# A change to a kernel

A Trainium2 kernel in raw Bass. Each change is traced through the code before it is run; then its result is given, and at the end why.

## The inputs

From the reference program:

~~~python
kernel_name = 'mk_metaformer_d1_conv_nchw256_r2_adef15'
~~~

The reference program's inputs, by name, type and shape:

~~~text
x: float32 [16, 128, 32, 32]
L0_conv_W_qkv: float32 [384, 128]
L0_conv_W_out: float32 [128, 128]
L0_conv_b_out: float32 [128]
L0_conv_g_norm: float32 [128]
L0_conv_g_out: float32 [128]
L0_ffn_gate_w: float32 [128, 8]
L0_ffn_gate_b: float32 [8]
L0_ffn_W1: float32 [8, 128, 256]
L0_ffn_b1: float32 [8, 256]
L0_ffn_W2: float32 [8, 256, 128]
L0_ffn_b2: float32 [8, 128]
~~~

## The kernel

This version passes the check below. Parts that the changes do not touch are left out, as marked.

~~~python
from contextlib import ExitStack
import concourse.bass as bass
from concourse import mybir
ALU = mybir.AluOpType
ACT = mybir.ActivationFunctionType
X_AXIS = mybir.AxisListType.X
F32 = mybir.dt.float32
BF16 = mybir.dt.bfloat16
I32 = mybir.dt.int32
P = 128
BATCH, CH, TOK = 16, 128, 1024
TILES = TOK // P
HALF = TOK // 2
HT = HALF // P
HEADS, HEAD_DIM = 4, 32
EXPERTS, HIDDEN = 8, 256
KT = HIDDEN // P
LN_C_EPS, LN_T_EPS, RMS_EPS = 1e-6, 1e-5, 1e-12
GROUPS = (2,) * 8
MAX_GROUP = max(GROUPS)
FIRST = tuple(sum(GROUPS[:g]) for g in range(len(GROUPS)))
ROWS = 256
SUB = ROWS // P
BLOCKS = tuple(2 * TOK * size // ROWS + EXPERTS - 1 for size in GROUPS)
BLOCK0 = tuple(sum(BLOCKS[:g]) for g in range(len(GROUPS)))
MAX_BLOCKS, ALL_BLOCKS = max(BLOCKS), sum(BLOCKS)
MOST = MAX_GROUP * TOK // ROWS
CAP = MAX_GROUP * TOK + ROWS
REGION = EXPERTS * CAP + (EXPERTS - 1) * ROWS
WROW = 2 * HIDDEN + KT + CH + 2
B1_COL, B2_COL = 2 * HIDDEN, 2 * HIDDEN + KT
Q_COL, K_COL, V_COL = EXPERTS, EXPERTS + P, EXPERTS + 2 * P
QKV = V_COL + P
WIDE = P + EXPERTS
F_TILES = ((0, 1, 2), (3, 4, 5), (6, 7))
RING = 6
VALUES = 4
OUT_BUFS = 2
X1_RING, XF_RING, BACK_RING, YG_RING, OUT_RING = 8, 2, 3, 16, 4
PERIOD = 42
PACE = tuple((0.6, 0.6, 0.6, 0.8)[n] if n < 4 else 1.0 for n in range(BATCH))
START = tuple(int(4 * sum(PERIOD * PACE[m] for m in range(n))) / 4 for n in range(BATCH))
PE_SLOT = {"X0": 0.5, "X1": 2.25, "Q0": 15, "Q1": 16.25, "Q2": 17, "Q3": 19, "Q4": 20.25, "Q5": 21.5, "Q6": 22.25,
           "Q7": 23, "KT": 27, "KB": 30.75, "C": 37, "T0": 39, "CT": 40.75, "T1": 41.25, "M": 43.75, "F0": 46, "F1": 46.75,
           "F2": 48, "count": 86}
BANK_OF = {"X0": 2, "X1": 3, "Q0": 3, "Q1": 0, "Q2": 1, "Q3": 2, "Q4": 3, "Q5": 0, "Q6": 1, "Q7": 2, "KT": 0, "KB": 1,
           "C": 0, "T0": 1, "T1": 3, "CT": 0, "M": 0, "F0": 0, "F1": 1, "F2": 2, "count": 1, "Y0": 2, "Y1": 3}
ACT_SLOT = {"x_tok0": 1, "x_tok1": 3.75, "qkv": 15.75, "exp_q": 34, "exp_k": 34.25, "q_ch0": 40.75, "ctx_t": 41.75,
            "q_ch1": 42.25, "square0": 46.75, "square1": 48.5, "square2": 49, "exp": 76.5}
DVE_SLOT = {"bn1_0": 4.75, "bn1_1": 5.75, "stats1": 5.75, "inverse": 11.5, "gx": 24.25, "k_part": 24, "q_max": 26.75,
            "q_shift": 28, "k_max": 29, "k_shift": 31.5, "q_sum": 36, "q_norm": 36.75, "ctx": 39.75, "mix": 45.5,
            "norm0": 54, "norm1": 55, "norm2": 56, "x1": 58, "bn2_0": 59.5, "bn2_1": 60.75, "stats2": 62.25,
            "logits": 67, "scores": 72.25, "xf0": 77.75, "xf1": 79.25, "pick": 83, "place": 87.5, "table": 89}
POOL_SLOT = {"r1": 8.25, "rms": 51, "r2": 64.25, "send": 91}
SEND_STEP = FETCH_STEP = 1.25
LOAD_X = -12
UP, DOWN = 5.25, 10.5
XT, GELU, TAKE_Y = 1, 1.5, 1.5
BLOCK_AFTER, FETCH_AFTER, FETCH_PHASE = 3, 13, 28
SCALE, ADD, JOIN = 4, 6, 8.25
def at(n, slot):
    return START[n] + round(4 * PACE[n] * slot) / 4
def group_of(n):
    return max(g for g in range(len(GROUPS)) if FIRST[g] <= n)
def group_of_block(q):
    return max(g for g in range(len(GROUPS)) if BLOCK0[g] <= q)
def start_slot(g):
    last = FIRST[g] + GROUPS[g] - 1
    ready = at(last, POOL_SLOT["send"]) + 2 * TILES * SEND_STEP + BLOCK_AFTER
    return ready if g == 0 else max(ready, start_slot(g - 1) + PERIOD * GROUPS[g - 1])
def block_slot(q):
    g = group_of_block(q)
    return start_slot(g) + int(4 * PERIOD * GROUPS[g] * (q - BLOCK0[g]) / BLOCKS[g]) / 4
def fetch_slot(n):
    g = group_of(n)
    done = start_slot(g) + PERIOD * GROUPS[g] + FETCH_AFTER
    phase = START[BATCH - 1] + FETCH_PHASE
    turn = phase + PERIOD * -((phase - done) // PERIOD)
    if n > FIRST[g]:
        return fetch_slot(n - 1) + PERIOD
    return turn if g == 0 else max(turn, fetch_slot(n - 1) + PERIOD)
BLOCK_SLOT = [block_slot(q) for q in range(ALL_BLOCKS)]
FETCH_SLOT = [[fetch_slot(n) + FETCH_STEP * i for i in range(2 * TILES)] for n in range(BATCH)]
ADD_SLOT = [[FETCH_SLOT[n][2 * HT * (h + 1) - 1] + ADD for h in range(2)] for n in range(BATCH)]
JOIN_SLOT = [[FETCH_SLOT[n][2 * HT * (h + 1) - 1] + JOIN for h in range(2)] for n in range(BATCH)]
END = max(FETCH_SLOT[BATCH - 1]) + 40
def bank_order():
    names = list(PE_SLOT) + ["Y0", "Y1"]
    uses = [(at(n, PE_SLOT[name]), n, names.index(name), name) for n in range(BATCH) for name in PE_SLOT]
    uses += [(JOIN_SLOT[n][h], n, names.index(f"Y{h}"), f"Y{h}") for n in range(BATCH) for h in range(2)]
    return [(n, name) for _, n, _, name in sorted(uses)]
def wait(eng, sem, value):
    if value > 0:
        eng.wait_ge(sem, value)
def uses_before(q, r):
    return (q - r + RING - 1) // RING
def build(nc, x, w_qkv, w_out, b_out, g_norm, g_out, gate_w, gate_b, w1, b1, w2, b2, out):
    x_dram = x.rearrange("b c h w -> (b c) (h w)")
    out_dram = out.rearrange("b c h w -> (b c) (h w)")
    rows_in = [nc.dram_tensor(f"rows_in{i}", [REGION, CH], F32, kind="Internal").ap() for i in range(2)]
    rows_out = [nc.dram_tensor(f"rows_out{i}", [MAX_BLOCKS * ROWS, CH], F32, kind="Internal").ap() for i in range(OUT_BUFS)]
    experts = nc.dram_tensor("experts", [EXPERTS * P, WROW], F32, kind="Internal").ap()
    with ExitStack() as ctx:
        def sb(name, shape, dt=F32):
            return ctx.enter_context(nc.sbuf_tensor(name, shape, dt))
        def sem(name):
            return ctx.enter_context(nc.semaphore(name))
        ab = ctx.enter_context(nc.psum_tensor("ab", [P, 4, HALF], F32))
        h_ps = ctx.enter_context(nc.psum_tensor("h_ps", [P, 2, HALF], F32))
        t_ps = ctx.enter_context(nc.psum_tensor("t_ps", [P, HALF], F32))
        y_ps = ctx.enter_context(nc.psum_tensor("y_ps", [P, HALF], F32))
# ... lines 112 to 172 left out
        r2 = sb("r2", [P, TILES])
        xf_tok = sb("xf_tok", [P, XF_RING, TILES, CH])
        gate = sb("gate", [P, 6, TILES, EXPERTS])
        gate_stat = sb("gate_stat", [P, 6, TILES])
# ... lines 177 to 197 left out
        yb = sb("yb", [P, RING, SUB, CH])
        y_rows = sb("y_rows", [P, YG_RING, 2, CH])
        out_sb = sb("out_sb", [P, OUT_RING, HALF])
        s_load_qkv, s_load_small, s_experts = sem("load_qkv"), sem("load_small"), sem("experts_in_dram")
        s_spare = sem("spare_rows_zeroed")
        s_const, s_ident, s_before = sem("const_done"), sem("ident_done"), sem("before_done")
        s_index = sem("index_consts")
        s_fold = sem("gate_folded")
        s_wqkv, s_wtr, s_wready = sem("wqkv_centered"), sem("weights_transposed"), sem("weights_ready")
        s_x_in = [sem("x_in0"), sem("x_in1")]
        s_x_tr, s_x_tok = sem("x_transposed"), sem("x_tok_done")
        s_st1, s_r1 = sem("stats1_step"), sem("r1_done")
        s_qkv_mm, s_qkv = sem("qkv_product"), sem("qkv_scaled")
        s_q_max, s_k_part = sem("q_max"), sem("k_part_max")
        s_inverse, s_gate_x, s_logits = sem("inverse_done"), sem("gate_x_done"), sem("logits_step")
        s_q_sub, s_k_sub = sem("q_shifted"), sem("k_shifted")
        s_kt_mm, s_k_max, s_kb_mm = sem("k_max_transposed"), sem("k_max_step"), sem("k_max_spread")
        s_exp_q, s_exp_k = sem("exp_q_done"), sem("exp_k_done")
        s_q_sum, s_q_norm = sem("q_sum_step"), sem("q_normalised")
        s_c_mm, s_ctx = sem("context"), sem("context_step")
        s_ct_mm, s_ctx_t = sem("context_transposed"), sem("context_t_done")
        s_m_mm, s_mix = sem("mix_product"), sem("mix_done")
        s_q_tr, s_q_ch = sem("q_transposed"), sem("q_ch_done")
        s_fin, s_ss = sem("attention_out"), sem("square_sum")
        s_rms, s_y, s_x1 = sem("rms_step"), sem("normed_out"), sem("x1_done")
        s_st2, s_r2, s_xf = sem("stats2_step"), sem("r2_done"), sem("xf_done")
        s_gate, s_gate_exp = sem("gate_step"), sem("gate_exp")
        s_count, s_place, s_plan = sem("rows_counted"), sem("place_step"), sem("plan_step")
        s_back = sem("row_back_done")
        s_sent = [sem(f"rows_sent{i}") for i in range(4)]
        s_zeroed = sem("tail_rows_zeroed")
        s_xb = [sem(f"block_in{r}") for r in range(RING)]
        s_wb = [sem(f"weights_in{r}") for r in range(RING)]
        s_bt, s_xt = sem("block_transposed"), sem("xt_done")
        s_up, s_gelu, s_down = sem("up_done"), sem("gelu_done"), sem("down_done")
        s_yb = sem("block_out_done")
        s_stored = [sem(f"block_stored{r}") for r in range(RING)]
        s_fetched = [sem(f"rows_fetched{r}") for r in range(YG_RING)]
        s_scaled, s_half, s_added = sem("rows_weighted"), sem("first_share_added"), sem("both_shares_added")
        s_join, s_out_sb = sem("out_transposed"), sem("out_half_done")
        s_out = [sem(f"out_stored{r}") for r in range(OUT_RING)]
        ST1, ST2, GATE, PLACE, PLAN = 5, 7, 15, 5, 17
        WREADY = 6
        POOL_CONSTS = 6 + EXPERTS
        READ_OUT = {"X0": (s_x_tok, 2, 1), "X1": (s_x_tok, 2, 2), "KT": (s_k_max, 2, 1), "KB": (s_k_sub, 1, 1),
                    "C": (s_ctx, 2, 2), "CT": (s_ctx_t, 1, 1), "M": (s_mix, 1, 1), "T0": (s_q_ch, 2, 1),
                    "T1": (s_q_ch, 2, 2), "F0": (s_y, 3, 1), "F1": (s_y, 3, 2), "F2": (s_y, 3, 3),
                    "count": (s_place, PLACE, 2), "Y0": (s_out_sb, 2, 1), "Y1": (s_out_sb, 2, 2)}
        READ_OUT.update({f"Q{t}": (s_qkv, TILES, t + 1) for t in range(TILES)})
        order = bank_order()
        last_read = {}
        for i, (n, name) in enumerate(order):
            last_read[n, name] = None, 0
            for m, other in reversed(order[:i]):
                if BANK_OF[other] == BANK_OF[name]:
                    s, per, k = READ_OUT[other]
                    last_read[n, name] = s, m * per + k
                    break
        def all_stored(eng, blocks):
            for r in range(RING):
                eng.wait_ge(s_stored[r], 16 * uses_before(blocks, r))
        def ticks():
            first = int(at(0, LOAD_X) * 4)
            for tick in range(first, int(END * 4)):
                yield tick / 4
        block = ctx.enter_context(nc.Block())
        @block.sync
        def _(sp):
            def load_x(n):
                wait(sp, s_qkv_mm, (n - 1) * TILES)
                sp.dma_start(x_sb[:, n % 2, :], x_dram[n * P:(n + 1) * P, :]).then_inc(s_x_in[n % 2], 16)
            def values(at, count, top):
                _, got = nc.values_load_multi_w_load_instructions(
                    at, engines=[mybir.EngineType.SP], min_val=0, max_val=top,
                    skip_runtime_bounds_check_because="rows and experts are counted on the chip and clamped there")
                return got
            def zero_tails(p):
                sp.wait_ge(s_plan, PLAN * (p + 1))
                wait(sp, s_bt, BLOCK0[p - 1] if p > 0 else 0)
                first = 2 * MAX_BLOCKS
                for row in values(plan[0:1, p % 2, first:first + EXPERTS], EXPERTS, EXPERTS * CAP - ROWS):
                    sp.dma_start(rows_in[p % 2][bass.ds(row, ROWS), :].rearrange("(p s) c -> p (s c)", s=SUB),
                                 zeros[:, :]).then_inc(s_zeroed, 16)
            def load_block(q, rows):
                p = group_of_block(q)
                j, r = q - BLOCK0[p], q % RING
                if j == 0:
                    for n in range(FIRST[p], FIRST[p] + GROUPS[p]):
                        sp.wait_ge(s_sent[n % 4], 256 * (n // 4 + 1))
                    sp.wait_ge(s_zeroed, 16 * EXPERTS * (p + 1))
                if q == 0:
                    sp.wait_ge(s_experts, 16 * 5)
                    sp.wait_ge(s_spare, 16 * 2 * (EXPERTS - 1))
                if j % VALUES == 0:
                    some = min(VALUES, BLOCKS[p] - j)
                    rows[0] = values(plan[0:1, p % 2, j:j + some], some, REGION - ROWS)
                    rows[1] = values(plan[0:1, p % 2, MAX_BLOCKS + j:MAX_BLOCKS + j + some], some, (EXPERTS - 1) * P)
                wait(sp, s_bt, q - RING + 1)
                sp.dma_start(xb[:, r, :, :].rearrange("p s c -> p (s c)"),
                             rows_in[p % 2][bass.ds(rows[0][j % VALUES], ROWS), :].rearrange("(p s) c -> p (s c)", s=SUB)
                             ).then_inc(s_xb[r], 16)
                wait(sp, s_yb, q - RING + 1)
                sp.dma_start(wb[:, r, 0:B2_COL + CH],
                             experts[bass.ds(rows[1][j % VALUES], P), 0:B2_COL + CH]).then_inc(s_wb[r], 16)
            def store_block(q):
                p = group_of_block(q)
                j, r = q - BLOCK0[p], q % RING
                if j == 0 and p >= OUT_BUFS:
                    wait(sp, s_added, 2 * FIRST[p - OUT_BUFS + 1])
                sp.wait_ge(s_yb, q + 1)
                sp.dma_start(rows_out[p % OUT_BUFS][j * ROWS:(j + 1) * ROWS, :].rearrange("(p s) c -> p (s c)", s=SUB),
                             yb[:, r, :, :].rearrange("p s c -> p (s c)")).then_inc(s_stored[r], 16)
            def store_out(n, h):
                half = 2 * n + h
                sp.wait_ge(s_out_sb, half + 1)
                sp.dma_start(out_dram[n * P:(n + 1) * P, h * HALF:(h + 1) * HALF],
                             out_sb[:, half % OUT_RING, :]).then_inc(s_out[half % OUT_RING], 16)
            def load_experts():
                for k in range(KT):
                    sp.dma_start(wide[:, :, HIDDEN + k * CH:HIDDEN + (k + 1) * CH],
                                 w2[:, k * P:(k + 1) * P, :]).then_inc(s_experts, 16)
                sp.dma_start(wide[:, :, 0:HIDDEN], w1).then_inc(s_experts, 16)
                sp.dma_start(wide[:, :, B2_COL:B2_COL + CH],
                             b2.unsqueeze(1).broadcast_to((EXPERTS, P, CH))).then_inc(s_experts, 16)
                sp.wait_ge(s_wready, WREADY)
                sp.dma_start(wide[:, :, B1_COL:B2_COL].rearrange("e p k -> p e k"),
                             b1_t[:, :].rearrange("p (e k) -> p e k", k=KT)).then_inc(s_experts, 16)
                sp.wait_ge(s_const, POOL_CONSTS)
                for i in range(2):
                    for j in range(EXPERTS - 1):
                        spare = rows_in[i][EXPERTS * CAP + j * ROWS:EXPERTS * CAP + (j + 1) * ROWS, :]
                        sp.dma_start(spare.rearrange("(p s) c -> p (s c)", s=SUB), zeros[:, :]).then_inc(s_spare, 16)
            wide = experts.rearrange("(e p) w -> e p w", p=P)
            load_x(0)
            sp.dma_start(wqkv_raw[:, :, :], w_qkv.rearrange("(j o) c -> o j c", j=3)).then_inc(s_load_qkv, 16)
            sp.dma_start(g_norm_bc[:, :], g_norm.partition_broadcast(P)).then_inc(s_load_qkv, 16)
            load_x(1)
            load_experts()
            rows = {}
            for g in ticks():
                for n in range(2, BATCH):
                    if g == at(n, LOAD_X):
                        load_x(n)
# ... lines 341 to 343 left out
                for q in range(ALL_BLOCKS):
                    if g == BLOCK_SLOT[q] - 5:
                        load_block(q, rows)
                    if g == BLOCK_SLOT[q] + DOWN + 4:
                        store_block(q)
                for n in range(BATCH):
                    for h in range(2):
                        if g == JOIN_SLOT[n][h] + 3:
                            store_out(n, h)
            for r in range(OUT_RING):
                sp.wait_ge(s_out[r], 16 * (2 * BATCH // OUT_RING))
        @block.gpsimd
        def _(pool):
# ... lines 357 to 375 left out
                      channel_multiplier=0).then_inc(s_index, 1)
            pool.iota(block_i[:, :], pattern=[[1, MAX_BLOCKS]], base=0, channel_multiplier=0).then_inc(s_index, 1)
            def power(n, g):
                if g == at(n, POOL_SLOT["r1"]):
                    wait(pool, s_qkv, n * TILES)
                    pool.wait_ge(s_st1, n * ST1 + ST1)
                    pool.tensor_tensor(r1[:, :], st1[:, 4, :], minus_half[:, :], ALU.pow).then_inc(s_r1, 1)
                if g == at(n, POOL_SLOT["rms"]):
                    wait(pool, s_y, n * 3)
                    pool.wait_ge(s_ss, (n + 1) * TILES)
                    pool.tensor_tensor(ss[:, 1, :], ss[:, 0, :], rms_eps[:, :], ALU.add).then_inc(s_rms, 1)
                    pool.wait_ge(s_rms, n * 2 + 1)
                    pool.tensor_tensor(r_rms[:, :], ss[:, 1, :], minus_half[:, :], ALU.pow).then_inc(s_rms, 1)
                if g == at(n, POOL_SLOT["r2"]):
                    wait(pool, s_xf, n * 2)
                    pool.wait_ge(s_st2, n * ST2 + ST2)
                    pool.tensor_tensor(r2[:, :], st2[:, 3, :], minus_half[:, :], ALU.pow).then_inc(s_r2, 1)
            def send(n, i):
                t, k = i // 2, i % 2
                if i == 0:
                    pool.wait_ge(s_xf, n * 2 + 2)
                    pool.wait_ge(s_place, PLACE * (n + 1))
                    g = group_of(n)
                    wait(pool, s_bt, BLOCK0[g - 1] if g > 0 else 0)
                pool.indirect_dma_start(
                    out=rows_in[group_of(n) % 2],
                    out_offset=bass.IndirectOffsetOnAxis(ap=row_of[:, n % X1_RING, k, t:t + 1], axis=0),
                    in_=xf_tok[:, n % XF_RING, t, :], in_offset=None).then_inc(s_sent[n % 4], 16)
            def fetch(n, i):
                t, k, p = i // 2, i % 2, group_of(n)
                r = (n * TILES + t) % YG_RING
                if i == 0:
                    pool.wait_ge(s_back, p + 1)
                    all_stored(pool, BLOCK0[p] + BLOCKS[p])
                if k == 0 and t % HT == 0:
                    wait(pool, s_added, n * 2 + t // HT + 1 - YG_RING // HT)
                pool.indirect_dma_start(
                    out=y_rows[:, r, k, :], out_offset=None, in_=rows_out[p % OUT_BUFS][0:BLOCKS[p] * ROWS, :],
                    in_offset=bass.IndirectOffsetOnAxis(
                        ap=row_back[:, p % BACK_RING, n - FIRST[p], k, t:t + 1], axis=0)
                ).then_inc(s_fetched[r], 16)
            pool.wait_ge(s_const, POOL_CONSTS)
            for g in ticks():
                for n in range(BATCH):
                    power(n, g)
                    for i in range(2 * TILES):
                        if g == at(n, POOL_SLOT["send"]) + SEND_STEP * i:
                            send(n, i)
                        if g == FETCH_SLOT[n][i]:
                            fetch(n, i)
        @block.scalar
        def _(act):
            act.dma_start(w_out_raw[:, :], w_out).then_inc(s_load_small, 16)
            act.dma_start(g_out_bc[:, :], g_out.partition_broadcast(P)).then_inc(s_load_small, 16)
            act.dma_start(b_out_bc[:, 0:P], b_out.partition_broadcast(P)).then_inc(s_load_small, 16)
            act.dma_start(gate_b_bc[:, :], gate_b.partition_broadcast(P)).then_inc(s_load_small, 16)
            act.dma_start(gate_w_sb[:, :], gate_w).then_inc(s_load_small, 16)
            act.dma_start(g_out_col[:, :], g_out.unsqueeze(1)).then_inc(s_load_small, 16)
            act.dma_start(b_out_col[:, :], b_out.unsqueeze(1)).then_inc(s_load_small, 16)
            act.dma_start(b1_raw[:, :], b1.rearrange("e (k p) -> (e k) p", p=P)).then_inc(s_load_small, 16)
            def attention(n, g):
                for h in [h for h in range(2) if g == at(n, ACT_SLOT[f"x_tok{h}"])]:
                    if h == 0:
                        wait(act, s_x1, n - 1)
                    act.wait_ge(s_x_tr, n * 2 + h + 1)
                    act.activation(x_tok[:, n % 2, h * HT:(h + 1) * HT, :].rearrange("p t c -> p (t c)"),
                                   ab[:, BANK_OF[f"X{h}"], :], ACT.Copy).then_inc(s_x_tok, 1)
                for t in [t for t in range(TILES) if g == at(n, ACT_SLOT["qkv"] + 1.1 * t)]:
                    if t == 0:
                        act.wait_ge(s_r1, n + 1)
                        act.wait_ge(s_const, POOL_CONSTS)
                        wait(act, s_gate_x, n)
                        wait(act, s_c_mm, n)
                        wait(act, s_q_tr, n * 2)
                    act.wait_ge(s_qkv_mm, n * TILES + t + 1)
                    act.activation(qkv[:, t, 0:QKV], ab[:, BANK_OF[f"Q{t}"], 0:QKV], ACT.Copy,
                                   scale=r1[:, t:t + 1]).then_inc(s_qkv, 1)
# ... lines 453 to 468 left out
                for h in [h for h in range(3) if g == at(n, ACT_SLOT[f"square{h}"])]:
                    if h == 0:
                        wait(act, s_rms, n * 2)
                    act.wait_ge(s_fin, n * 3 + h + 1)
                    for k, t in enumerate(F_TILES[h]):
                        act.activation(square[:, t, :], ab[:, BANK_OF[f"F{h}"], k * WIDE:k * WIDE + P], ACT.Square,
                                       accum_out=ss[:, 0, t:t + 1]).then_inc(s_ss, 1)
# ... lines 476 to 478 left out
            def take_q(n, h):
                act.wait_ge(s_q_tr, n * 2 + h + 1)
                if h == 0:
                    wait(act, s_fin, (n - 1) * 3)
                act.activation(q_ch[:, n % 2, h * HALF:(h + 1) * HALF], ab[:, BANK_OF[f"T{h}"], :],
                               ACT.Copy).then_inc(s_q_ch, 1)
            def weigh(n, t):
                k = n * TILES + t
                r = k % YG_RING
                act.wait_ge(s_fetched[r], 32 * (k // YG_RING + 1))
                for i in range(2):
                    act.activation(y_rows[:, r, i, :], y_rows[:, r, i, :], ACT.Copy,
                                   scale=share[:, n % X1_RING, i, t:t + 1]).then_inc(s_scaled, 1)
            def take_xt(q):
                act.wait_ge(s_bt, q + 1)
                wait(act, s_up, q - 1)
                act.activation(xt[:, q % 2, :], t_ps[:, 0:ROWS], ACT.Copy).then_inc(s_xt, 1)
            def gelu(q, k):
                act.wait_ge(s_up, q + 1)
                if k == 0:
                    wait(act, s_down, q - 1)
                act.activation(hid[:, q % 2, k, :], h_ps[:, q % 2, k * ROWS:(k + 1) * ROWS], ACT.Gelu,
                               bias=wb[:, q % RING, B1_COL + k:B1_COL + k + 1]).then_inc(s_gelu, 1)
            def take_out(n, h):
                half = 2 * n + h
                r = half % OUT_RING
                act.wait_ge(s_join, half + 1)
                wait(act, s_out[r], 16 * (half // OUT_RING))
                act.activation(out_sb[:, r, :], ab[:, BANK_OF[f"Y{h}"], :], ACT.Copy).then_inc(s_out_sb, 1)
            for g in ticks():
                for n in range(BATCH):
                    attention(n, g)
                    for t in range(TILES):
                        if g == FETCH_SLOT[n][2 * t + 1] + SCALE:
                            weigh(n, t)
                for q in range(ALL_BLOCKS):
                    if g == BLOCK_SLOT[q] + XT:
                        take_xt(q)
                    for k in range(KT):
                        if g == BLOCK_SLOT[q] + UP + GELU + 0.5 * k:
                            gelu(q, k)
                for n in range(BATCH):
                    for h in range(2):
                        if g == JOIN_SLOT[n][h] + 1.25:
                            take_out(n, h)
        @block.vector
        def _(dve):
            def then(ins, sem, value):
                ins.then_inc(sem, 1)
                dve.wait_ge(sem, value)
            for i in range(HEADS):
                rows = slice(i * HEAD_DIM, (i + 1) * HEAD_DIM)
                for j in range(HEADS):
                    dve.memset(head_mask[rows, j * HEAD_DIM:(j + 1) * HEAD_DIM],
                               float(HEAD_DIM) ** -0.5 if i == j else 0.0).then_inc(s_index, 1)
            dve.memset(picked[:, TILES, :], 0.0).then_inc(s_index, 1)
            consts = 4 + HEADS * HEADS + 1
# ... lines 536 to 540 left out
            then(dve.tensor_reduce(w_mean[:, :], wqkv_c[:, :, :], X_AXIS, ALU.add), s_wqkv, 2)
            then(dve.tensor_scalar(w_mean[:, :], w_mean[:, :], 1.0 / CH, None, ALU.mult), s_wqkv, 3)
            for j in range(3):
                dve.tensor_scalar(wqkv_raw[:, j, :], wqkv_c[:, j, :], w_mean[:, j:j + 1], None,
                                  ALU.subtract).then_inc(s_wqkv, 1)
            dve.wait_ge(s_wtr, 1)
            dve.tensor_copy(wqkv_t[:, Q_COL:QKV], h_ps[:, 0, 0:3 * P]).then_inc(s_wqkv, 1)
            dve.wait_ge(s_load_small, 16 * 8)
            dve.tensor_scalar(g_out_bc[:, :], g_out_bc[:, :], float(CH) ** 0.5, None, ALU.mult).then_inc(s_wready, 1)
            dve.tensor_scalar(b_out_bc[:, 0:P], b_out_bc[:, 0:P], 1.0 / HEADS, None, ALU.mult).then_inc(s_wready, 1)
            dve.tensor_scalar(b_out_rows[:, :], ones[:, :], b_out_col[:, 0:1], None, ALU.mult).then_inc(s_fold, 1)
            dve.wait_ge(s_wtr, 2)
            dve.tensor_copy(w_out_t[:, 0:P], h_ps[:, 1, 0:P]).then_inc(s_wready, 1)
# ... lines 554 to 560 left out
            dve.tensor_copy(w_out_t[:, P:WIDE], h_ps[:, 1, 0:EXPERTS]).then_inc(s_wready, 1)
            dve.tensor_scalar(b_out_bc[:, P:WIDE], h_ps[:, 1, P:WIDE], 1.0 / HEADS, None, ALU.mult).then_inc(s_wready, 1)
            dve.wait_ge(s_index, consts)
            dve.tensor_copy(region[:, :], region_i[:, :]).then_inc(s_index, 1)
            dve.tensor_copy(full[:, :], full_i[:, :]).then_inc(s_index, 1)
            dve.tensor_scalar(upto[:, :, :], upto_i[:, :, :], 0.0, None, ALU.is_ge).then_inc(s_index, 1)
            dve.tensor_copy(block_no[:, :], block_i[:, :]).then_inc(s_index, 1)
            dve.tensor_scalar(block_row[:, :], block_i[:, :], float(ROWS), None, ALU.mult).then_inc(s_index, 1)
            dve.wait_ge(s_index, consts + 5)
            dve.wait_ge(s_wready, WREADY)
            def per_head(k):
                return q_stat[:, k, :].rearrange("p (t h) -> p t h", h=HEADS)
            def over_dims(k):
                return per_head(k).unsqueeze(3).broadcast_to((P, TILES, HEADS, HEAD_DIM))
            q_heads = qkv[:, :, Q_COL:K_COL].rearrange("p t (h d) -> p t h d", d=HEAD_DIM)
            def attention(n, g):
# ... lines 577 to 609 left out
                if g == at(n, DVE_SLOT["k_max"]):
                    dve.wait_ge(s_kt_mm, n + 1)
                    then(dve.tensor_reduce(k_max[:, :], ab[:, BANK_OF["KT"], 0:P], X_AXIS, ALU.max), s_k_max, n * 2 + 1)
                    wait(dve, s_kb_mm, n)
                    dve.tensor_scalar(k_diag[:, :], ident[:, :], k_max[:, 0:1], None, ALU.mult).then_inc(s_k_max, 1)
                if g == at(n, DVE_SLOT["k_shift"]):
                    dve.wait_ge(s_kb_mm, n + 1)
# ... lines 617 to 638 left out
                for h in [h for h in range(3) if g == at(n, DVE_SLOT[f"norm{h}"])]:
# ... lines 640 to 644 left out
                    bank = ab[:, BANK_OF[f"F{h}"], :]
                    for k, t in enumerate(tiles):
                        dve.scalar_tensor_tensor(
                            out=x1_tok[:, n % X1_RING, t, :], in0=bank[:, k * WIDE:k * WIDE + P],
# ... lines 649 to 658 left out
                for h in [h for h in range(2) if g == at(n, DVE_SLOT[f"bn2_{h}"])]:
                    if h == 0:
                        dve.wait_ge(s_x1, n + 1)
                        wait(dve, s_r2, n)
                    for t in range(h * HT, (h + 1) * HT):
                        last = dve.bn_stats(bn2[:, t, :], x1[:, t, :])
                    if h == 1:
                        last.then_inc(s_st2, 1)
                if g == at(n, DVE_SLOT["stats2"]):
                    dve.wait_ge(s_st2, n * ST2 + 1)
                    stats2(n * ST2)
                if g == at(n, DVE_SLOT["logits"]):
                    dve.wait_ge(s_y, n * 3 + 3)
                    then(dve.tensor_tensor(gate_f[:, :, :], gate_f[:, :, :], gate_x[:, n % 2, :, :], ALU.add),
                         s_logits, n * 3 + 1)
                    dve.wait_ge(s_r2, n + 1)
                    then(dve.tensor_tensor(gate_f[:, :, :], gate_f[:, :, :], over_experts(r2[:, :]), ALU.mult),
                         s_logits, n * 3 + 2)
                    wait(dve, s_gate, n * GATE)
                    dve.tensor_tensor(logits, gate_f[:, :, :], gate_b_bc[:, :].unsqueeze(1).broadcast_to(
                        (P, TILES, EXPERTS)), ALU.add).then_inc(s_logits, 1)
                if g == at(n, DVE_SLOT["scores"]):
                    scores(n)
                for h in [h for h in range(2) if g == at(n, DVE_SLOT[f"xf{h}"])]:
                    if h == 0:
                        dve.wait_ge(s_r2, n + 1)
                        if n >= XF_RING:
                            dve.wait_ge(s_sent[(n - XF_RING) % 4], 256 * ((n - XF_RING) // 4 + 1))
                    for t in range(h * HT, (h + 1) * HT):
                        last = dve.tensor_scalar(xf_tok[:, n % XF_RING, t, :], x1[:, t, :], st2[:, 5, t:t + 1],
                                                 r2[:, t:t + 1], ALU.subtract, ALU.mult)
                    last.then_inc(s_xf, 1)
                if g == at(n, DVE_SLOT["pick"]):
                    choose(n)
                if g == at(n, DVE_SLOT["place"]):
                    find_rows(n)
                if g == at(n, DVE_SLOT["table"]) and n + 1 in FIRST + (BATCH,):
                    make_plan(group_of(n))
            def stats1(base):
                mean_e, m2_e, mean_o, m2_o = (bn1[:, :, k] for k in (1, 2, 4, 5))
                dve.tensor_tensor(st1[:, 0, :], mean_e, mean_o, ALU.subtract)
                then(dve.tensor_tensor(st1[:, 1, :], m2_e, m2_o, ALU.add), s_st1, base + 2)
                dve.tensor_scalar(st1[:, 3, :], st1[:, 1, :], 1.0 / CH, RMS_EPS * LN_C_EPS / CH, ALU.mult, ALU.add)
                then(dve.scalar_tensor_tensor(out=st1[:, 2, :], in0=st1[:, 0, :], scalar=0.25, in1=st1[:, 0, :],
                                              op0=ALU.mult, op1=ALU.mult), s_st1, base + 3)
                then(dve.tensor_tensor(st1[:, 2, :], st1[:, 2, :], st1[:, 3, :], ALU.add), s_st1, base + 4)
                dve.tensor_scalar(st1[:, 4, :], st1[:, 2, :], 1.0 + RMS_EPS / CH, None, ALU.mult).then_inc(s_st1, 1)
            def stats2(base):
                mean_e, m2_e, mean_o, m2_o = (bn2[:, :, k] for k in (1, 2, 4, 5))
                then(dve.tensor_tensor(st2[:, 0, :], mean_e, mean_o, ALU.subtract), s_st2, base + 2)
                then(dve.tensor_tensor(st2[:, 4, :], mean_e, mean_o, ALU.add), s_st2, base + 3)
                then(dve.tensor_tensor(st2[:, 1, :], m2_e, m2_o, ALU.add), s_st2, base + 4)
                dve.tensor_scalar(st2[:, 5, :], st2[:, 4, :], 0.5, None, ALU.mult)
                dve.tensor_scalar(st2[:, 1, :], st2[:, 1, :], 1.0 / CH, LN_T_EPS, ALU.mult, ALU.add).then_inc(s_st2, 1)
                then(dve.scalar_tensor_tensor(out=st2[:, 2, :], in0=st2[:, 0, :], scalar=0.25, in1=st2[:, 0, :],
                                              op0=ALU.mult, op1=ALU.mult), s_st2, base + 6)
                dve.tensor_tensor(st2[:, 3, :], st2[:, 1, :], st2[:, 2, :], ALU.add).then_inc(s_st2, 1)
# ... lines 716 to 718 left out
            def over_experts(stat):
                return stat.unsqueeze(2).broadcast_to((P, TILES, EXPERTS))
            def scores(n):
                dve.wait_ge(s_logits, n * 3 + 3)
                base, first_of = n * GATE, pick[:, n - FIRST[group_of(n)], 0, :, :]
                then(dve.tensor_reduce(top, logits, X_AXIS, ALU.max), s_gate, base + 1)
                wait(dve, s_gate_exp, n)
                then(dve.tensor_tensor(below, logits, over_experts(top), ALU.subtract), s_gate, base + 2)
                then(dve.scalar_tensor_tensor(out=work, in0=below, scalar=0.0, in1=ranks, op0=ALU.is_equal,
                                              op1=ALU.mult), s_gate, base + 3)
                then(dve.tensor_reduce(best, work, X_AXIS, ALU.max), s_gate, base + 4)
                then(dve.tensor_tensor(first_of, work, over_experts(best), ALU.is_equal), s_gate, base + 5)
# ... lines 731 to 747 left out
            def find_rows(n):
                base, i = n * PLACE, n - FIRST[group_of(n)]
                counts = ab[:, BANK_OF["count"], 0:(TILES + 1) * EXPERTS].rearrange("p (t e) -> p t e", e=EXPERTS)
                start = region[:, :] if i == 0 else start_row[:, (n - 1) % 2, :]
                dve.wait_ge(s_count, n + 1)
                dve.tensor_tensor(start_row[:, n % 2, :], counts[:, TILES, :], start, ALU.add).then_inc(s_place, 1)
# ... lines 754 to 761 left out
            def make_plan(p):
# ... lines 763 to 801 left out
                dve.wait_ge(s_plan, base + PLAN)
                wait(dve, s_added, FIRST[p - BACK_RING + 1] * 2 if p >= BACK_RING else 0)
                dve.tensor_tensor(row_back[:, p % BACK_RING, 0:size, :, :].rearrange("p i k t -> p (i k t)"),
                                  moved_by[:, 0:size, :, :].rearrange("p i k t -> p (i k t)"),
                                  row_f[:, 0:size, :, :].rearrange("p i k t -> p (i k t)"), ALU.add).then_inc(s_back, 1)
            def take_y(q):
                dve.wait_ge(s_down, q + 1)
                wait(dve, s_stored[q % RING], 16 * (q // RING))
                dve.tensor_tensor(yb[:, q % RING, :, :], y_ps[:, 0:ROWS].rearrange("p (s c) -> p s c", c=CH),
                                  wb[:, q % RING, B2_COL:B2_COL + CH].unsqueeze(1).broadcast_to((P, SUB, CH)),
                                  ALU.add).then_inc(s_yb, 1)
            def add_rows(n, h):
                half = 2 * n + h
                r = half * HT % YG_RING
                acc = x1_tok[:, n % X1_RING, h * HT:(h + 1) * HT, :]
                dve.wait_ge(s_scaled, (half + 1) * 2 * HT)
                then(dve.tensor_tensor(acc, acc, y_rows[:, r:r + HT, 0, :], ALU.add), s_half, half + 1)
                dve.tensor_tensor(acc, acc, y_rows[:, r:r + HT, 1, :], ALU.add).then_inc(s_added, 1)
            for g in ticks():
                for n in range(BATCH):
                    attention(n, g)
                for q in range(ALL_BLOCKS):
                    if g == BLOCK_SLOT[q] + DOWN + TAKE_Y:
                        take_y(q)
                for n in range(BATCH):
                    for h in range(2):
                        if g == ADD_SLOT[n][h]:
                            add_rows(n, h)
        @block.tensor
        def _(pe):
            def claim(n, name):
                s, count = last_read[n, name]
                if s is not None:
                    wait(pe, s, count)
                return ab[:, BANK_OF[name], :]
            def turn(n, name, src, done):
                bank = claim(n, name)
                for k in range(HT):
                    last = pe.transpose(bank[:, k * P:(k + 1) * P], src(k), ident[:, :])
                last.then_inc(done, 1)
            def attention(n, g):
                for h in [h for h in range(2) if g == at(n, PE_SLOT[f"X{h}"])]:
                    if h == 0:
                        pe.wait_ge(s_x_in[n % 2], 16 * (n // 2 + 1))
                    if h == 0 and n == 0:
                        pe.wait_ge(s_ident, 2)
                    turn(n, f"X{h}", lambda k: x_sb[:, n % 2, (h * HT + k) * P:(h * HT + k + 1) * P], s_x_tr)
                for t in [t for t in range(TILES) if g == at(n, PE_SLOT[f"Q{t}"])]:
                    if t == 0:
                        pe.wait_ge(s_wqkv, 8)
                    pe.matmul(claim(n, f"Q{t}")[:, 0:QKV], x_sb[:, n % 2, t * P:(t + 1) * P], wqkv_t[:, :], start=True,
                              stop=True).then_inc(s_qkv_mm, 1)
                if g == at(n, PE_SLOT["KT"]):
                    pe.wait_ge(s_k_part, n * 3 + 3)
                    pe.transpose(claim(n, "KT")[:, 0:P], k_part[:, :], ident[:, :]).then_inc(s_kt_mm, 1)
                if g == at(n, PE_SLOT["KB"]):
                    pe.wait_ge(s_k_max, n * 2 + 2)
                    pe.matmul(claim(n, "KB")[:, 0:P], ones[:, :], k_diag[:, :], start=True, stop=True).then_inc(s_kb_mm, 1)
                if g == at(n, PE_SLOT["C"]):
                    pe.wait_ge(s_exp_k, n + 1)
# ... lines 862 to 866 left out
                if g == at(n, PE_SLOT["T0"]):
                    pe.wait_ge(s_q_norm, n + 1)
                    turn(n, "T0", lambda k: qkv[:, k, Q_COL:K_COL], s_q_tr)
                if g == at(n, PE_SLOT["CT"]):
                    pe.wait_ge(s_ctx, n * 2 + 2)
                    pe.transpose(claim(n, "CT")[:, 0:P], ctx_d[:, :], ident[:, :]).then_inc(s_ct_mm, 1)
                if g == at(n, PE_SLOT["T1"]):
                    turn(n, "T1", lambda k: qkv[:, HT + k, Q_COL:K_COL], s_q_tr)
                if g == at(n, PE_SLOT["M"]):
                    pe.wait_ge(s_ctx_t, n + 1)
                    pe.wait_ge(s_wready, WREADY)
                    pe.matmul(claim(n, "M")[:, 0:WIDE], ctx_t[:, :], w_out_t[:, :], start=True,
                              stop=True).then_inc(s_m_mm, 1)
                for h in [h for h in range(3) if g == at(n, PE_SLOT[f"F{h}"])]:
                    if h == 0:
                        pe.wait_ge(s_mix, n + 1)
                        pe.wait_ge(s_q_ch, n * 2 + 2)
                    bank = claim(n, f"F{h}")
                    for k, t in enumerate(F_TILES[h]):
                        last = pe.matmul(bank[:, k * WIDE:(k + 1) * WIDE], q_ch[:, n % 2, t * P:(t + 1) * P],
                                         mix[:, n % 2, :], start=True, stop=True)
                    last.then_inc(s_fin, 1)
                if g == at(n, PE_SLOT["count"]):
                    pe.wait_ge(s_gate, (n + 1) * GATE)
                    bank = claim(n, "count")
                    if n == 0:
                        pe.wait_ge(s_before, 2)
                    pe.matmul(bank[:, 0:(TILES + 1) * EXPERTS], before_bf[:, :], picked[:, :, :].rearrange("p t e -> p (t e)"), start=True,
                              stop=False)
                    for t in range(TILES):
                        later = TILES - t
                        last = pe.matmul(bank[:, (t + 1) * EXPERTS:(TILES + 1) * EXPERTS].rearrange(
                            "p (t e) -> p t e", e=EXPERTS), ones_bf[:, :],
                            picked[:, t, :].unsqueeze(1).broadcast_to((P, later, EXPERTS)), start=False,
                            stop=t == TILES - 1)
                    last.then_inc(s_count, 1)
            def turn_block(q):
                r = q % RING
                pe.wait_ge(s_xb[r], 16 * (q // RING + 1))
                wait(pe, s_xt, q)
                for i in range(SUB):
                    last = pe.transpose(t_ps[:, i * P:(i + 1) * P], xb[:, r, i, :], ident[:, :])
                last.then_inc(s_bt, 1)
            def up(q):
                r = q % RING
                pe.wait_ge(s_wb[r], 16 * (q // RING + 1))
                pe.wait_ge(s_xt, q + 1)
                wait(pe, s_gelu, (q - 1) * KT)
                for k in range(KT):
                    last = pe.matmul(h_ps[:, q % 2, k * ROWS:(k + 1) * ROWS], wb[:, r, k * P:(k + 1) * P],
                                     xt[:, q % 2, :], start=True, stop=True)
                last.then_inc(s_up, 1)
            def down(q):
                r = q % RING
                pe.wait_ge(s_gelu, (q + 1) * KT)
                wait(pe, s_yb, q)
                for i in range(SUB):
                    for k in range(KT):
                        last = pe.matmul(y_ps[:, i * P:(i + 1) * P], hid[:, q % 2, k, i * P:(i + 1) * P],
                                         wb[:, r, HIDDEN + k * CH:HIDDEN + (k + 1) * CH], start=k == 0,
                                         stop=k == KT - 1)
                last.then_inc(s_down, 1)
            def join(n, h):
                pe.wait_ge(s_added, n * 2 + h + 1)
                turn(n, f"Y{h}", lambda k: x1_tok[:, n % X1_RING, h * HT + k, :], s_join)
            def prepare_weights():
                pe.wait_ge(s_wqkv, 6)
# ... lines 934 to 941 left out
                pe.transpose(h_ps[:, 1, P:P + n_b1], b1_raw[:, :], ident[0:n_b1, 0:n_b1])
                pe.matmul(h_ps[:, 1, 2 * P:P + WIDE], ones[:, :], gate_w_sb[:, :], start=True, stop=True).then_inc(s_wtr, 1)
                pe.wait_ge(s_fold, 3)
                pe.wait_ge(s_wready, 4)
                pe.matmul(h_ps[:, 1, 0:EXPERTS], w_out_raw[:, :], gate_g[:, :], start=True, stop=True)
                pe.matmul(h_ps[:, 1, P:WIDE], b_out_rows[:, :], gate_g[:, :], start=True, stop=True).then_inc(s_wtr, 1)
            for g in ticks():
                if g == at(0, PE_SLOT["Q0"] - 1):
                    prepare_weights()
                for n in range(BATCH):
                    attention(n, g)
                    for h in range(2):
# ... lines 954 to 962 left out
_INS = ['x', 'L0_conv_W_qkv', 'L0_conv_W_out', 'L0_conv_b_out', 'L0_conv_g_norm', 'L0_conv_g_out',
        'L0_ffn_gate_w', 'L0_ffn_gate_b', 'L0_ffn_W1', 'L0_ffn_b1', 'L0_ffn_W2', 'L0_ffn_b2']
_OUTS = [((16, 128, 32, 32), 'float32')]
def kernel(**inputs):
# ... lines 967 to 969 left out
    from concourse.bass_utils import run_bass_kernel_spmd as _run
    nc = _bacc.Bacc("TRN2", target_bir_lowering=False, num_devices=1)
    arrays, args = {}, []
    for name in _INS:
        a = _np.ascontiguousarray(inputs[name])
        arrays[f"in_{name}_dram"] = a
        args.append(nc.dram_tensor(f"in_{name}_dram", a.shape, _mybir.dt.from_np(a.dtype), kind="ExternalInput").ap())
    for i, (shape, dtype) in enumerate(_OUTS):
        dt = _mybir.dt.from_np(_np.dtype(dtype))
        args.append(nc.dram_tensor(f"out_{i}_dram", shape, dt, kind="ExternalOutput").ap())
# ... lines 980 to 984 left out
~~~

## The check

Each version is built for the chip and then run in the instruction-level simulator with its race detector on. The run must end, and the outputs must be finite and agree with the reference within bounds. A version can fail by a data race, a semaphore race, a deadlock, NaN or inf, wrong values, a read of memory that it has not written, or a refusal by the build. The simulator fills memory that was never written with NaN and refuses most reads of bytes that still belong to an earlier tile. The race detector takes semaphore waits and drains, with what follows from them, as order. Queue order serves between TensorE's matmuls and transposes, except in the row-tile case below; on another engine it does not order a compute instruction's write after an earlier compute instruction's read, whatever the distance. It also counts as data races, when nothing orders them, two engines on one PSUM bank and 32-partition quadrant, reads included; two matmuls from different row tiles of one tiling mode into one bank and quadrant; and two Pool instructions in which different Q7 cores both read or both write the same 16 partitions, the cores being counted from each operand's start partition. A wait on an engine's compute instruction covers its earlier compute instructions. Most reads of SBUF or PSUM bytes last written under another tensor's name are refused, padding included.

## Change 1, to the kernel above

~~~diff
--- before.py
+++ after.py
@@ -36,6 +36,7 @@
 RING = 6
 VALUES = 4
 OUT_BUFS = 2
+MOVING = 3
 X1_RING, XF_RING, BACK_RING, YG_RING, OUT_RING = 8, 2, 3, 16, 4
 PERIOD = 42
 PACE = tuple((0.6, 0.6, 0.6, 0.8)[n] if n < 4 else 1.0 for n in range(BATCH))
@@ -401,6 +402,12 @@
                     out=rows_in[group_of(n) % 2],
                     out_offset=bass.IndirectOffsetOnAxis(ap=row_of[:, n % X1_RING, k, t:t + 1], axis=0),
                     in_=xf_tok[:, n % XF_RING, t, :], in_offset=None).then_inc(s_sent[n % 4], 16)
+            def landed(n, i, back):
+                if back:
+                    r = (n * TILES + i // 2) % YG_RING
+                    pool.wait_ge(s_fetched[r], 16 * ((n * TILES + i // 2) // YG_RING * 2 + i % 2 + 1))
+                else:
+                    pool.wait_ge(s_sent[n % 4], 16 * (n // 4 * 2 * TILES + i + 1))
             def fetch(n, i):
                 t, k, p = i // 2, i % 2, group_of(n)
                 r = (n * TILES + t) % YG_RING
@@ -415,13 +422,24 @@
                         ap=row_back[:, p % BACK_RING, n - FIRST[p], k, t:t + 1], axis=0)
                 ).then_inc(s_fetched[r], 16)
             pool.wait_ge(s_const, POOL_CONSTS)
+            moves = sorted([(at(n, POOL_SLOT["send"]) + SEND_STEP * i, n, i, False) for n in range(BATCH)
+                            for i in range(2 * TILES)] +
+                           [(FETCH_SLOT[n][i], n, i, True) for n in range(BATCH) for i in range(2 * TILES)],
+                           key=lambda m: m[:3])
+            turn = {(n, i, back): k for k, (_, n, i, back) in enumerate(moves)}
+            def room(n, i, back):
+                k = turn[n, i, back] - MOVING
+                if k >= 0:
+                    landed(*moves[k][1:])
             for g in ticks():
                 for n in range(BATCH):
                     power(n, g)
                     for i in range(2 * TILES):
                         if g == at(n, POOL_SLOT["send"]) + SEND_STEP * i:
+                            room(n, i, False)
                             send(n, i)
                         if g == FETCH_SLOT[n][i]:
+                            room(n, i, True)
                             fetch(n, i)
         @block.scalar
         def _(act):
~~~

### Trace

1. The hunks in order.
   - `MOVING = 3`: a new constant, with no buffer behind it.
   - `landed(n, i, back)`: new Pool waits on `s_fetched[r]` (16 semaphores) and `s_sent[n % 4]` (4 semaphores).
   - `moves`, `turn`, `room`: build-time Python that lists all 512 indirect DMAs and picks the one three places earlier.
   - `room(...)` is called before each `send` and each `fetch`. No tile, PSUM bank, shape or address changes, so there is no space sum to form.

2. Does `turn` name the real issue order? The list is sorted by slot, then `n`, then `i`. The loop runs ticks, then `n`, then `i`, with send tested before fetch. On a full tie the sort is stable, and sends come first in the list. For n=0 the send base is round(4·0.6·91)/4 = 54.5, so the sends fall at 54.5, 55.75, ... 73.25. Image 1 starts at 25 + 54.5 = 79.5. The first sixteen moves are therefore image 0's sends, i = 0..15. Slots are multiples of 0.25, as ticks are, so every listed move is issued. The order matches.

3. Can a wait name a DMA that is not yet issued? `k = turn - 3` always points to an earlier instruction on Pool's own queue. For k < 0 nothing is waited on: sends 0, 1 and 2 of image 0 go free. The last move, k = 511, waits for move 508. A landed DMA needs no later instruction; its own waits stood before its issue. The added waits only delay Pool on something already under way, so no cycle comes from them.

4. Are the target values reachable?
   - `s_sent[n % 4]` gets 16 DMAs per image, 256 in all. For n=0, i=0 the target is 16; for n=0, i=15 it is 256; for n=4, i=0 it is 16·(16+1) = 272; for n=15, i=15 it is 16·(3·16+16) = 1024. The old full wait is 256·(n//4+1), which is also 1024 for n=15.
   - `s_fetched[r]` gets two DMAs per use. For n=0, t=0 the targets are 16 and 32; for n=2, t=0 (tile 16, r=0) they are 48 and 64; for the last tile, 127, r=15, they are 16·(7·2+1) = 240 and 256. `weigh` waits for 32·(127//16+1) = 256.
   
   The totals agree.

5. Do new names collide? `turn` in the Pool block is a dictionary local to that function, and the TensorE block defines its own `turn`. `moves[k][1:]` gives `(n, i, back)`, the three arguments that `landed` takes. Python accepts this.

6. Which increments can meet the first new wait? Before send(0,3), `room(0, 3, False)` computes k = 0 and issues `pool.wait_ge(s_sent[0], 16 * (0 + 0 + 1))`, so 16. At that point sends 0, 1 and 2 have all been issued, each with `.then_inc(s_sent[n % 4], 16)` on the same semaphore. No earlier wait orders send 1 or send 2 after send 0 has landed.

   The Trainium skill's DMA page says a DMA's 16 is made of separate increments from up to 16 engines that finish independently, and that two DMAs in flight on one semaphore can fill each other's count. Value 16 can thus come from a mix of sends 0, 1 and 2, or from send 1 alone if it ends first. The wait is meant to say that send 0 landed, but different increments can meet it.

7. Does the shared Pool queue close that question? The same page states that descriptors on one queue start in order, while completion is not ordered between DMAs, and nothing orders the 16 engines. Issue order on Pool therefore does not order the increments. No other wait stands between sends 0 and 2: `send` waits only at i == 0, on `s_xf`, `s_place` and `s_bt`. `power` may run between them but waits only on compute semaphores. The suspicion stays open.

8. A middle trip. Before send(0,8), the target is 16·(5+1) = 96 while sends 6 and 7 may be in flight. Even if all earlier sends had landed, the last 16 could come from send 5, 6 or 7. The pattern repeats for every image. The trip at i=15, target 256, is different: within image 0 no further send adds to `s_sent[0]`, so its full value is exact.

9. The fetch side. Two fetches, k=0 and k=1, of one tile share `s_fetched[r]`. Three fetches after k=0 of tile 0, the wait asks for 16 when both k=0 and k=1 are issued; either DMA, or parts of both, can make 16. The wait for 32 is exact, since no third DMA on that r is issued before `s_added` allows it. Half the fetch waits where the moves run consecutively are therefore ambiguous too.

10. How did the old code wait on these semaphores? `load_block` waits on `s_sent` for `256 * (n // 4 + 1)`, all sixteen DMAs of the image. `xf` waits for the same full value. `weigh` waits for `32 * (...)`, both fetches of the slot. Each is a full count of what is in flight, so no partial mix can meet it. The new waits are the first to use values inside a batch.

11. Does data depend on the new waits? `send` still reads `xf_tok` and `row_of` behind the old waits, and `fetch` still follows `s_back`, `all_stored` and `s_added`. Nothing is removed, so no data access loses its order, no bytes are read sooner, and values would be unchanged. The later landing of sends only delays consumers, which wait on full counts.

12. `choose`, `find_rows`, `make_plan` and parts of `attention` are left out; the new waits touch only Pool's indirect DMAs and the semaphores printed here.

13. Weighing. Deadlock, data race and wrong values find no support. The fault found is the intermediate wait on a semaphore that several unordered DMAs increment, first met at send(0,3) with `s_sent[0] >= 16`. It stands on every schedule as a wait that different increments can meet, so the forecast is a semaphore race. The remaining chance of passing rests on the detector taking DMAs of one queue as completing in order, which the Trainium skill denies.

Verdict before the run: it fails with a semaphore race (chance of passing: 14 in 100).

### Result

The version failed with a semaphore race.

~~~text
SemaphoreRace: Pool (I-4132) waits for semaphore $156 rows_sent0 >= 16, which can be met by Pool (I-4115) (incremented it to 16) and also by Pool (I-4129) (incremented it to 48): on hardware the wait may pass after either.
~~~

## Trying a fix

Steps 6 and 9 found this fault: the wait `rows_sent0 >= 16` is the one before send(0,3), and both Pool I-4115 and I-4129 can meet it. Every semaphore needs at most one DMA in flight, so sends rotate by `i % 4`, fetches by `i`, and consumers recount.

~~~diff
--- before.py
+++ after.py
@@ -284,6 +284,6 @@
                 j, r = q - BLOCK0[p], q % RING
                 if j == 0:
-                    for n in range(FIRST[p], FIRST[p] + GROUPS[p]):
-                        sp.wait_ge(s_sent[n % 4], 256 * (n // 4 + 1))
+                    for sent in s_sent:
+                        sp.wait_ge(sent, 64 * (FIRST[p] + GROUPS[p]))
                     sp.wait_ge(s_zeroed, 16 * EXPERTS * (p + 1))
                 if q == 0:
@@ -402,11 +402,10 @@
                     out=rows_in[group_of(n) % 2],
                     out_offset=bass.IndirectOffsetOnAxis(ap=row_of[:, n % X1_RING, k, t:t + 1], axis=0),
-                    in_=xf_tok[:, n % XF_RING, t, :], in_offset=None).then_inc(s_sent[n % 4], 16)
+                    in_=xf_tok[:, n % XF_RING, t, :], in_offset=None).then_inc(s_sent[i % 4], 16)
             def landed(n, i, back):
                 if back:
-                    r = (n * TILES + i // 2) % YG_RING
-                    pool.wait_ge(s_fetched[r], 16 * ((n * TILES + i // 2) // YG_RING * 2 + i % 2 + 1))
+                    pool.wait_ge(s_fetched[i], 16 * (n + 1))
                 else:
-                    pool.wait_ge(s_sent[n % 4], 16 * (n // 4 * 2 * TILES + i + 1))
+                    pool.wait_ge(s_sent[i % 4], 16 * (4 * n + i // 4 + 1))
             def fetch(n, i):
                 t, k, p = i // 2, i % 2, group_of(n)
@@ -421,5 +420,5 @@
                     in_offset=bass.IndirectOffsetOnAxis(
                         ap=row_back[:, p % BACK_RING, n - FIRST[p], k, t:t + 1], axis=0)
-                ).then_inc(s_fetched[r], 16)
+                ).then_inc(s_fetched[i], 16)
             pool.wait_ge(s_const, POOL_CONSTS)
             moves = sorted([(at(n, POOL_SLOT["send"]) + SEND_STEP * i, n, i, False) for n in range(BATCH)
@@ -504,5 +503,6 @@
                 k = n * TILES + t
                 r = k % YG_RING
-                act.wait_ge(s_fetched[r], 32 * (k // YG_RING + 1))
+                for i in range(2):
+                    act.wait_ge(s_fetched[2 * t + i], 16 * (n + 1))
                 for i in range(2):
                     act.activation(y_rows[:, r, i, :], y_rows[:, r, i, :], ACT.Copy,
@@ -702,5 +702,6 @@
                         dve.wait_ge(s_r2, n + 1)
                         if n >= XF_RING:
-                            dve.wait_ge(s_sent[(n - XF_RING) % 4], 256 * ((n - XF_RING) // 4 + 1))
+                            for sent in s_sent:
+                                dve.wait_ge(sent, 64 * (n - XF_RING + 1))
                     for t in range(h * HT, (h + 1) * HT):
                         last = dve.tensor_scalar(xf_tok[:, n % XF_RING, t, :], x1[:, t, :], st2[:, 5, t:t + 1],
~~~

Each send semaphore is reused four sends later and each fetch semaphore sixteen fetches later. The wait three moves back has by then covered its previous increment, so every count is exact. Consumers wait for 64 per image on all four send semaphores, ending at 1024, and for both fetch semaphores of a tile, ending at 256. No semaphore is added. The remaining risk is a left-out line that still uses the old counts. Chance of passing: 90 in 100.

The patched version passed the check.

The run confirms that the patch cures the race; it was not run on a chip. The limit of three moves stays. It gives up freedom in `MOVING`: above 4, sends sharing `s_sent[i % 4]` overlap again. Sixteen send semaphores indexed by `i` would be another mend (not run). The previous send on a semaphore lies at least four moves back, so what covers it at the latest is the wait made before the preceding move, not a wait made three moves back. "Every semaphore needs at most one DMA in flight" is too strong: the first kernel's full counts passed without that. The `s_fetched` hunks were not tested alone.

## Why change 1 failed

The deciding rule, from the Trainium skill's DMA page and the message: DMAs in flight on one semaphore can fill each other's count, so an intermediate value names none of them. Before the change, full counts of the batch protected these lines.

On a chip the early pass is real by the skill page, but these waits only limit how many DMAs are in flight. Every data consumer keeps a full count, so no harm to results follows from the code (not run).

The trace in hindsight. The forecast was right. Steps 6 and 7 decided it, and they hold.

The result settles step 13's doubt: the checker does not take DMAs of one queue as completing in order. Step 9's `s_fetched` ambiguity was not reported, and no run tested it alone; the patched version lacks it, since each fetch semaphore has one DMA in flight. Steps 3 and 11, on deadlock and unchanged values, are not run for the failing version; the patched version, with the same limit of three moves, ended with values within bounds. No verdict rested on left-out lines.

To carry over. When a change adds a wait for part of a DMA batch's count, list every DMA on that semaphore that the value does not count. The wait is exact only if each of these is ordered after the wait, or after the DMAs that the value counts. A full total of a batch meets this when the next batch is so ordered, and so does a smaller value when each DMA on the semaphore is issued only after the one before it has landed, as in the patched version.
